# A change to a kernel

A Trainium2 kernel in raw Bass. Each change is traced through the code before it is run; then its result is given, and at the end why.

## The inputs

From the reference program:

~~~python
kernel_name = 'mk_xattn_seq_d4_seqx_r4_3291c4'
~~~

The reference program's inputs, by name, type and shape:

~~~text
x: float32 [16, 128, 256]
ctx_768: float32 [16, 128, 192]
mask_BxS2_if1: int32 [16, 128]
L0_xattn_ln1_g: float32 [256]
L0_xattn_ln1_b: float32 [256]
L0_xattn_a1_Wq: float32 [256, 1024]
L0_xattn_a1_Wk: float32 [256, 1024]
L0_xattn_a1_Wv: float32 [256, 1024]
L0_xattn_a1_Wo: float32 [1024, 256]
L0_xattn_a1_bo: float32 [256]
L0_xattn_ln2_g: float32 [256]
L0_xattn_ln2_b: float32 [256]
L0_xattn_a2_Wq: float32 [256, 1024]
L0_xattn_a2_Wk: float32 [192, 1024]
L0_xattn_a2_Wv: float32 [192, 1024]
L0_xattn_a2_Wo: float32 [1024, 256]
L0_xattn_a2_bo: float32 [256]
L0_xattn_ln3_g: float32 [256]
L0_xattn_ln3_b: float32 [256]
L0_xattn_ff_Wp: float32 [256, 2048]
L0_xattn_ff_bp: float32 [2048]
L0_xattn_ff_Wo: float32 [1024, 256]
L0_xattn_ff_bo: float32 [256]
L1_xattn_Wq: float32 [256, 2048]
L1_xattn_Wk: float32 [192, 2048]
L1_xattn_Wv: float32 [192, 2048]
L1_xattn_Wo: float32 [2048, 256]
L1_xattn_gamma: float32 [256]
L1_xattn_beta: float32 [256]
L2_xattn_Wq: float32 [256, 1024]
L2_xattn_Wk: float32 [192, 1024]
L2_xattn_Wv: float32 [192, 1024]
L2_xattn_Wo: float32 [1024, 256]
L2_xattn_bo: float32 [256]
L2_xattn_gamma: float32 [256]
L2_xattn_beta: float32 [256]
L3_xattn_Wq1: float32 [256, 1024]
L3_xattn_Wk1: float32 [256, 1024]
L3_xattn_Wv1: float32 [256, 1024]
L3_xattn_Wo1: float32 [1024, 256]
L3_xattn_bo1: float32 [256]
L3_xattn_Wq2: float32 [256, 1024]
L3_xattn_Wk2: float32 [192, 1024]
L3_xattn_Wv2: float32 [192, 1024]
L3_xattn_Wo2: float32 [1024, 256]
L3_xattn_bo2: float32 [256]
L3_xattn_Wp: float32 [256, 2048]
L3_xattn_bp: float32 [2048]
L3_xattn_W2: float32 [1024, 256]
L3_xattn_b2: float32 [256]
L3_xattn_g1: float32 [256]
L3_xattn_be1: float32 [256]
L3_xattn_g2: float32 [256]
L3_xattn_be2: float32 [256]
L3_xattn_g3: float32 [256]
L3_xattn_be3: float32 [256]
~~~

## The kernel

This version passes the check below. Parts that the changes do not touch are left out, as marked.

~~~python
from contextlib import ExitStack
import concourse.bass as bass
from concourse import mybir
ALU = mybir.AluOpType
ACT = mybir.ActivationFunctionType
F32 = mybir.dt.float32
F32R = mybir.dt.float32r
I32 = mybir.dt.int32
AX_X = mybir.AxisListType.X
P = 128
B = 16
D = 256
DC = 192
DB = DC - P
INNER = 1024
HD = 64
PAIRS = INNER // P
HID = 1024
H1 = 8
D1 = 256
GROUPS = B // 2
GT = 2 * P
# ... lines 23 to 25 left out
CH = 1024
SELF, CROSS, FF, L1 = "self", "cross", "ff", "l1"
KIND = [SELF, CROSS, FF, L1, CROSS, SELF, CROSS, FF]
LAST = len(KIND) - 1
L1PH = KIND.index(L1)
# ... lines 31 to 48 left out
V_SCALE = [1.0, 1.0, None, None, HD ** -0.5, 1.0, 1.0, None]
# ... lines 50 to 53 left out
PREP_USES = {SELF: 2, CROSS: 4, FF: 2, L1: 2}
# ... lines 55 to 58 left out
def attends(ph):
    return ph <= LAST and KIND[ph] in (SELF, CROSS)
LOOP = 2
# ... lines 62 to 64 left out
    after = later(ph, g, left, 1)
# ... lines 66 to 68 left out
        after = later(ph, g, left, 2)
# ... lines 70 to 72 left out
    after = later(ph, g, left, 1)
    return None if after[0] in (L1PH, LAST + 1) and left == 0 else after
# ... lines 75 to 87 left out
def body_uses(ph, left):
# ... lines 89 to 100 stand in the diff
    G_BASE.append(_n + opening_uses(_p))
    _n = G_BASE[-1] + (GROUPS - 2) * body_uses(_p, LOOP) + body_uses(_p, 1) + body_uses(_p, 0)
G_BASE.append(_n)
assert all(n % 2 == 0 for n in G_BASE)
def uses_before(ph, g):
    if isinstance(g, int) and g == GROUPS - 1:
        return G_BASE[ph] + (GROUPS - 2) * body_uses(ph, LOOP) + body_uses(ph, 1)
    return G_BASE[ph] + g * body_uses(ph, LOOP)
# ... lines 109 to 122 left out
def merges_before(ph, g):
    return 2 * norms_before(ph, 0 if KIND[ph] == L1 else g)
def build(nc, t, out):
    with ExitStack() as ctx:
        def sb(name, shape, dt=F32):
            return ctx.enter_context(nc.sbuf_tensor(name, shape, dt))
        def sem(name):
            return ctx.enter_context(nc.semaphore(name))
        X = sb("X", [P, B, D])
        XB = sb("XB", [P, 2, D])
        WAh, WAl = sb("WAh", [P, 6 * CH], F32R), sb("WAl", [P, 6 * CH], F32R)
        WBh, WBl = sb("WBh", [P, 2 * CH], F32R), sb("WBl", [P, 2 * CH], F32R)
        raw = sb("raw", [P, 8 * CH])
        big = sb("big", [P, 8 * CH])
        Oh, Ol = sb("Oh", [P, 2 * CH], F32R), sb("Ol", [P, 2 * CH], F32R)
        hTh, hTl = sb("hTh", [P, 2, GT], F32R), sb("hTl", [P, 2, GT], F32R)
        hTf = sb("hTf", [P, 2, GT])
        cRaw = sb("cRaw", [P, 2, 2 * P])
        cTh, cTl = sb("cTh", [P, 2, GT], F32R), sb("cTl", [P, 2, GT], F32R)
        Z = sb("Z", [P, 2, D])
        Pr = sb("Pr", [P, 4, 4 * P])
        PT = sb("PT", [P, 2, 4 * P])
        ident = sb("ident", [P, P])
# ... lines 146 to 158 left out
        V = big[:, 6 * CH:8 * CH].rearrange("p (b n) -> p b n", b=2)
# ... lines 160 to 164 left out
        R1, R2, R3 = sb("R1", [P, 2, D]), sb("R2", [P, 2, D]), sb("R3", [P, 2, D])
        mask_row = big[0:1, 24 * GT:24 * GT + B * P].bitcast(I32)
# ... lines 167 to 172 stand in the diff
        raw_v1 = big[:, 0:4 * CH].rearrange("p (c n) -> p c n", c=2)
        raw_o1 = big[:, 4 * CH:8 * CH].rearrange("p (c n) -> p c n", c=16)
        NA = 12 * P
        psS = [ctx.enter_context(nc.psum_tensor(f"psS{i}", [P, 512], F32)) for i in range(4)]
        psO = [ctx.enter_context(nc.psum_tensor(f"psO{i}", [P, 512], F32)) for i in range(2)]
        psG = [ctx.enter_context(nc.psum_tensor(f"psG{i}", [P, 512], F32)) for i in range(2)]
# ... lines 179 to 187 left out
        context_loaded = sem("context_loaded")
# ... lines 189 to 194 stand in the diff
        g_full = sem("g_full")
        m_full, merged = sem("m_full"), sem("merged")
        g_drained = [sem("g_drained0"), sem("g_drained1")]
        ln_step = sem("ln_step")
        z_ready = sem("z_ready")
# ... lines 200 to 205 left out
        ones_ready = sem("ones_ready")
# ... lines 207 to 221 left out
        post_done = sem("post_done")
        pre_turned, pre_q, pre_k = sem("pre_turned"), sem("pre_q"), sem("pre_k")
        pre_full, pre_hi, pre_lo = sem("pre_full"), sem("pre_hi"), sem("pre_lo")
# ... lines 225 to 255 left out
        def stacked(ph, c):
            return KIND[ph] == CROSS and c in (3, 5)
# ... lines 258 to 274 left out
        def chunk(c):
            return slice(c * CH, (c + 1) * CH)
        def opens(g):
# ... lines 278 to 285 stand in the diff
            body(ph, GROUPS - 1, 0)
        @block.sync
        def _(sp):
# ... lines 289 to 314 left out
            for n, ((to, src), loaded) in enumerate(zip(rows_of(0), first_loaded)):
                sp.dma_start(to, src).then_inc(loaded, 16)
                if n == 1:
                    sp.dma_start(X[:, 2:4, :], xs[:, 2:4, :]).then_inc(x_second_loaded, 16)
            sp.dma_start(X[:, 4:B, :], xs[:, 4:B, :]).then_inc(x_rest_loaded, 16)
# ... lines 320 to 325 stand in the diff
                        sp.wait_ge(wb_split, wb_due(ph, B_CHUNKS[ph]))
                    load_weights(ph + 1)
                if ph + 1 == L1PH:
                    sp.wait_ge(m_full, merges_before(ph, 0))
                    sp.dma_start(raw_v1[:, 0, :], t["L1_xattn_Wv"][0:P, :]).then_inc(big_loaded, 16)
                    sp.dma_start(raw_v1[0:DB, 1, :], t["L1_xattn_Wv"][P:DC, :]).then_inc(big_loaded, 16)
                    sp.dma_start(raw_o1, t["L1_xattn_Wo"].rearrange("(c p) n -> p c n", p=P)).then_inc(big_loaded, 16)
                if ph == L1PH:
                    load_context(ph, 0)
                    sp.wait_ge(pre_turned, H1)
# ... lines 336 to 342 stand in the diff
            pool.memset(ident[:, :], 0.0).then_inc(ident_ready, 1)
            pool.wait_ge(ident_ready, 1)
            pool.affine_select(out=ident[:, :], in_=ident[:, :], compare_op=ALU.not_equal, fill=1.0, base=0,
# ... lines 346 to 353 stand in the diff
                pool.wait_ge(rsum_ready, qb + i + 1)
                p4 = Pr[:, i % 4, :].rearrange("p (h n) -> p h n", h=4)
                pool.tensor_tensor(p4, p4, rsum[:, i % 4, :].unsqueeze(2).to_broadcast([P, 4, P]),
                                   ALU.mult).then_inc(p_ready, 1)
            def body(ph, g, left):
# ... lines 359 to 361 left out
                if KIND[ph] != L1:
# ... lines 363 to 369 stand in the diff
                    for m in range(8):
                        pool.wait_ge(gh_done, gh_due(ph, g, m + 1))
                        pool.tensor_tensor(Ol[:, m * GT:(m + 1) * GT], Uf[:, m % 4, :],
                                           Oh[:, m * GT:(m + 1) * GT].bitcast(F32), ALU.subtract).then_inc(gl_done, 1)
# ... lines 374 to 385 left out
        def _(act):
            act.dma_start(norm_cols[:, :, :, :], t["norm_columns"]).then_inc(norms_loaded, 16)
# ... lines 388 to 401 stand in the diff
                    return
                for c in range(2):
                    ins = act.activation(hTh[:, c, b * P:(b + 1) * P], ps[:, c * P:(c + 1) * P], ACT.Identity,
                                         scale=norm_cols[:, ph, 0, c:c + 1], bias=norm_cols[:, ph, 1, c:c + 1])
                ins.then_inc(x_turned, 1)
            def turn_c_batch(ph, b, use, k):
                ps = psG[k]
# ... lines 409 to 414 left out
            def turn_x(ph, g, first):
                for b in range(2):
                    turn_x_batch(ph, b, first[0] + b, (first[1] + b) % 2)
            def turn_c(ph, first):
                for b in range(2):
                    turn_c_batch(ph, b, first[0] + b, (first[1] + b) % 2)
            def exps(ph, g, i, scores):
                qb = quads_before(ph, g)
                act.wait_ge(max_ready, qb + i + 1)
                for h in range(4):
                    ins = act.activation(Pr[:, i % 4, h * P:(h + 1) * P], scores[:, h * P:(h + 1) * P], ACT.Exp,
                                         bias=negmax[:, i % 4, h:h + 1], accum_out=esum[:, i % 4, h:h + 1])
                ins.then_inc(exp_done, 1)
# ... lines 428 to 431 left out
            def drain_q(ph, u, use, k=0):
                act.wait_ge(g_full, use + 1)
                act.activation(Q[:, 2 * u:2 * u + 2, :], psG[k][:, :].rearrange("p (f n) -> p f n", f=2),
                               ACT.Copy, scale=Q_SCALE[ph]).then_inc(g_drained[k], 1)
            def round_b(ph, c):
                act.wait_ge(first_loaded[3] if ph == 0 else raw_loaded, 16 if ph == 0 else raw_due(ph))
                act.activation(WBh[:, chunk(c)], raw[:, chunk(6 + c)], ACT.Copy).then_inc(wb_rounded, 1)
            def drain_k(u, use):
                act.wait_ge(g_full, use + 1)
                act.activation(K[:, 2 * u:2 * u + 2, :], psG[1][:, :].rearrange("p (f n) -> p f n", f=2),
                               ACT.Copy).then_inc(g_drained[1], 1)
            def drain_v(ph, half, use):
                act.wait_ge(g_full, use + 1)
                act.activation(V[:, 1, half * 512:(half + 1) * 512], psG[1][:, :], ACT.Copy,
                               scale=V_SCALE[ph]).then_inc(g_drained[1], 1)
            def project(ph, use):
                for u in range(4):
# ... lines 449 to 451 left out
                    if ph and u != 1:
                        act.wait_ge(g_full, G_BASE[ph] - opening_uses(ph))
# ... lines 454 to 488 stand in the diff
                if not proj:
                    exps(ph, g, 5, psS[1])
                round_o(ph, g, 1)
# ... lines 492 to 498 stand in the diff
                    drain_k(3, ub + 7)
                    drain_v(proj[0], 0, ub + 9)
# ... lines 501 to 510 stand in the diff
                    drain_v(proj[0], 1, ub + 11)
                order = tail_order(nxt)
                for use, k in zip(order, ring_places(order)):
                    if use[0] in "XC":
                        turn = turn_x_batch if use[0] == "X" else turn_c_batch
# ... lines 516 to 523 stand in the diff
                if opens(g):
                    act.wait_ge(params_loaded, 16 * PARAMS)
                def gate(m):
# ... lines 527 to 529 left out
                    act.activation(GE[:, m % 4, :], hidden_ps[m % 4][:, GT:2 * GT], ACT.Gelu,
                                   bias=bias[:, 8 + m:9 + m]).then_inc(gelu_done, 1)
# ... lines 532 to 542 stand in the diff
                    turn_x(*nxt, (ub, 0))
            def reassociated(ph, g, left):
                nxt, ub, qb = prepared(ph, g, left), uses_before(ph, g), quads_before(ph, g)
# ... lines 546 to 566 left out
                if left:
                    drain_t(2, ub + at("T2"), 0)
                round_u(2)
                drain_turned(ph, g, 3)
# ... lines 571 to 576 stand in the diff
                if left:
                    turn_c_batch(ph, 0, ub + at("C0"), 1)
                    drain_t(4, ub + at("T4"), 0)
                    turn_c_batch(ph, 1, ub + at("C1"), 0)
                    drain_t(5, ub + at("T5"), 1)
                if left >= 2:
                    turn_x(*nxt, (ub + at("X0"), 0))
# ... lines 584 to 590 stand in the diff
                act.activation(PT[:, i % 2, :], psS[0][:, :], ACT.Copy).then_inc(pt_ready, 1)
            def drain_t(u, use, k):
                act.wait_ge(g_full, use + 1)
                act.activation(TT[:, 2 * u:2 * u + 2, :], psG[k][:, :].rearrange("p (m n) -> p m n", m=2),
                               ACT.Copy, scale=D1 ** -0.5).then_inc(g_drained[k], 1)
# ... lines 596 to 601 left out
            for c in range(4):
                act.wait_ge(first_loaded[c // 2], 16)
                round_chunk(0, c)
                if c == 1:
                    act.wait_ge(norms_loaded, 16)
                    turn_x(0, 0, (0, 0))
# ... lines 608 to 613 stand in the diff
                            act.wait_ge(pre_turned, n + 1)
                            if n >= 2:
                                act.wait_ge(pre_full, n - 1)
                            act.activation(Pr[:, 2 * s, :], psS[s][:, :], ACT.Copy).then_inc(pre_q, 1)
# ... lines 618 to 632 stand in the diff
            def moments_part(step, done, st, m, y, a, c, e, n):
# ... lines 634 to 662 left out
            def norm_part(ph, g, n):
# ... lines 664 to 673 left out
                else:
                    dve.wait_ge(ln_step, done + LN_STEPS)
                    for b in range(2):
                        dve.tensor_scalar(Z[:, b:b + 1, :], X[:, bass.ds(2 * g + b, 1), :], means[:, b:b + 1], rstd[:, 3, b:b + 1],
                                          ALU.subtract, ALU.mult).then_inc(z_ready, 1)
            def normalise_tokens(ph, g):
# ... lines 680 to 699 stand in the diff
                dve.wait_ge(c_turned, 2 * context_preps_before(ph, g) + b + 1)
# ... lines 701 to 706 left out
            def turn_x(ph, g, first):
                for b in range(2):
                    turn_x_batch(ph, g, b, first[0] + b, (first[1] + b) % 2)
            def turn_c(ph, g, first):
                for b in range(2):
                    turn_c_batch(ph, g, b, first[0] + b, (first[1] + b) % 2)
# ... lines 713 to 718 left out
            def score_maxima(ph, g, i):
                dve.wait_ge(s_full, quads_before(ph, g) + i + 1)
                ps = l1_ps[i % 3] if KIND[ph] == L1 else psS[i % 4]
                maxima(ph, g, i, ps[:, :].rearrange("p (h n) -> p h n", h=4))
            def reciprocals(ph, g, i):
                dve.wait_ge(exp_done, quads_before(ph, g) + i + 1)
                dve.reciprocal(rsum[:, i % 4, :], esum[:, i % 4, :]).then_inc(rsum_ready, 1)
            def drain_turned(ph, g, i):
                dve.wait_ge(t_full, quads_before(ph, g) + i + 1)
                dve.tensor_copy(PA[:, i % 4, :], psS[i % 4][:, :]).then_inc(pt_ready, 1)
            def low_o(ph, g, o):
                dve.wait_ge(o_rounded, o_before(ph, g) + o + 1)
                dve.tensor_tensor(o_parts(Ol, o), psO[o % 2][:, :].rearrange("p (b n) -> p b n", b=2),
                                  o_parts(Oh, o).bitcast(F32), ALU.subtract).then_inc(o_drained, 1)
            def residual(ph, g, b, sums=psO):
                dve.wait_ge(m_full, merges_before(ph, g) + b + 1)
                dve.wait_ge(xb_ready, norms_before(ph, g) + 1)
                dve.tensor_tensor(X[:, bass.ds(2 * g + b, 1), :], sums[b][:, 0:D].unsqueeze(1), XB[:, b:b + 1, :],
                                  ALU.add).then_inc(merged, 1)
            def own_writes(ph, g):
# ... lines 739 to 745 stand in the diff
            def drain_q(ph, u, use):
# ... lines 747 to 756 stand in the diff
                        norm_part(ph, 1, n)
# ... lines 758 to 766 left out
                drain_k(0, use + 4, 0)
                if ph:
                    low_chunk(ph, 5)
# ... lines 770 to 795 stand in the diff
                own_writes(ph, g)
                def norms(start, end):
                    if nxt:
                        for n in range(start, end):
                            norm_part(*nxt, n)
# ... lines 801 to 803 left out
                drain_turned(ph, g, 2)
                norms(3, 6)
# ... lines 806 to 846 stand in the diff
                    score_maxima(*proj, 0)
                    score_maxima(*proj, 1)
                    drain_v(proj[0], 1, ub + 10)
# ... lines 850 to 867 left out
            def mlp(ph, g, left):
                nxt, ub = prepared(ph, g, left), uses_before(ph, g)
                bias = hid_cols[:, list(HIDDEN_BIAS).index(ph), :]
# ... lines 871 to 884 stand in the diff
                if nxt:
                    turn_x(*nxt, (ub, 0))
                for b in range(2):
                    residual(ph, g, b)
            def reassociated(ph, g, left):
                nxt, ub, qb = prepared(ph, g, left), uses_before(ph, g), quads_before(ph, g)
# ... lines 891 to 911 left out
                def norms(start, end):
                    if nxt:
# ... lines 914 to 922 stand in the diff
                score_maxima(ph, g, 2)
# ... lines 924 to 930 left out
                reciprocals(ph, g, 3)
                if left:
# ... lines 933 to 951 stand in the diff
# ... lines 952 to 957 left out
            POST_PARTS = 17
# ... lines 959 to 985 left out
            def low_b(ph, c):
                dve.wait_ge(wb_rounded, wb_due(ph, c + 1))
                dve.tensor_tensor(WBl[:, chunk(c)], raw[:, chunk(6 + c)], WBh[:, chunk(c)].bitcast(F32),
# ... lines 989 to 998 stand in the diff
                low_chunk(0, c)
                if c == 1:
                    turn_x(0, 0, (0, 0))
            for ph in range(len(KIND)):
# ... lines 1003 to 1008 stand in the diff
                        if n >= 2:
                            dve.wait_ge(pre_full, n - 1)
                        dve.tensor_copy(Pr[:, 2 * s + 1, 0:2 * DC], psO[s][:, 0:2 * DC]).then_inc(pre_k, 1)
                        if n >= 2:
                            low_product(n - 2)
                    low_product(2 * H1 - 2)
# ... lines 1015 to 1027 stand in the diff
                    normalise_tokens(ph, 1)
# ... lines 1029 to 1041 stand in the diff
            def three(ps, lh, ll, rh, rl, start, stop):
# ... lines 1043 to 1047 left out
            def turn_x_batch(ph, g, b, k, free):
                free(k)
                pe.wait_ge(z_ready, 2 * (GROUPS * ph + g) + b + 1)
                for c in range(2):
                    ins = pe.transpose(psG[k % 2][:, c * P:(c + 1) * P], Z[:, b, c * P:(c + 1) * P], ident[:, :])
                ins.then_inc(g_full, 1)
            def turn_c_batch(ph, g, b, k, free):
                if b == 0:
                    pe.wait_ge(context_loaded, 32 * (context_preps_before(ph, g) + 1))
                free(k)
# ... lines 1058 to 1063 stand in the diff
            def turn_c(ph, g, first, free):
                for b in range(2):
                    turn_c_batch(ph, g, b, first + b, free)
            def turn_probabilities(ph, g, i):
                qb = quads_before(ph, g)
                ps = psS[0 if KIND[ph] == L1 else i % 4]
# ... lines 1070 to 1119 left out
            def attention(ph, g, left):
# ... lines 1121 to 1123 left out
                def free(k):
                    bank_free(ph, g, k)
# ... lines 1126 to 1168 left out
                if not proj:
# ... lines 1170 to 1184 left out
                    merge_quarter(3)
# ... lines 1186 to 1196 stand in the diff
                weigh(1)
# ... lines 1198 to 1217 left out
                def free(k):
                    bank_free(ph, g, k)
# ... lines 1220 to 1261 left out
            def reassociated(ph, g, left):
# ... lines 1263 to 1265 left out
                def free(k):
                    bank_free(ph, g, k)
# ... lines 1268 to 1307 left out
                next_tiles(2)
# ... lines 1309 to 1320 stand in the diff
                    turn_c_batch(ph, g + 1, 1, at("C1"), free)
# ... lines 1322 to 1328 left out
            def stream_by_a(u, k, free):
                free(k)
                for m in (2 * u, 2 * u + 1):
                    for c in range(2):
                        at = c * NA + m * P
                        ins = three(psG[k % 2][:, (m % 2) * GT:(m % 2 + 1) * GT], WAh[:, at:at + P], WAl[:, at:at + P],
                                    hTh[:, c, :], hTl[:, c, :], c == 0, c == 1)
                ins.then_inc(g_full, 1)
# ... lines 1337 to 1384 left out
            for ph in range(len(KIND)):
                if KIND[ph] == L1:
                    first = (G_BASE[ph] - opening_uses(ph)) // 2
# ... lines 1388 to 1408 stand in the diff
                        free(1)
                    for k in range(7):
                        project(ph, k % 4, k, free, k >= 4)
# ... lines 1412 to 1429 stand in the diff
    import concourse.bacc as bacc
# ... lines 1431 to 1448 left out
~~~

## The check

Each version is built for the chip and then run in the instruction-level simulator with its race detector on. The run must end, and the outputs must be finite and agree with the reference within bounds. A version can fail by a data race, a semaphore race, a deadlock, NaN or inf, wrong values, a read of memory that it has not written, or a refusal by the build. The simulator fills memory that was never written with NaN and refuses most reads of bytes that still belong to an earlier tile. The race detector takes semaphore waits and drains, with what follows from them, as order. Queue order serves between TensorE's matmuls and transposes, except in the row-tile case below; on another engine it does not order a compute instruction's write after an earlier compute instruction's read, whatever the distance. It also counts as data races, when nothing orders them, two engines on one PSUM bank and 32-partition quadrant, reads included; two matmuls from different row tiles of one tiling mode into one bank and quadrant; and two Pool instructions in which different Q7 cores both read or both write the same 16 partitions, the cores being counted from each operand's start partition. A wait on an engine's compute instruction covers its earlier compute instructions. Most reads of SBUF or PSUM bytes last written under another tensor's name are refused, padding included.

## Change 1, to the kernel above

~~~diff
--- before.py
+++ after.py
@@ -89,12 +89,12 @@
     if KIND[ph] == L1:
         return len(l1_order(left))
     return 12 * bool(projected(ph, 0, left)) + prep_uses(prepared(ph, 0, left))
+def context_uses(ph):
+    return 2 * (KIND[ph] == CROSS)
 def opening_uses(ph):
     if attends(ph) and not (ph and attends(ph - 1)):
-        return 12 + PREP_USES[KIND[ph]] + (PREP_USES[KIND[ph]] if ph == 0 else 0)
+        return 12 + context_uses(ph) + (PREP_USES[KIND[ph]] if ph == 0 else 0)
     return 12 if KIND[ph] == L1 else 0
-def opening_places(ph):
-    return (10, 12) if KIND[ph] == CROSS else (12, 10)
 G_BASE = []
 _n = 0
 for _p in range(LAST + 1):
@@ -167,6 +167,8 @@
         mask_tile = WBh[:, 12 * P:12 * P + GT]
         mask_added = mask_tile[0:1, :]
         ones_top = sb("ones_top", [P, P], F32R)
+        lower_minus = sb("lower_minus", [P, 1])
+        table_row = sb("table_row", [1, 2])
         U_hi, U_lo = (Oh, WBh), (Ol, WBl)
         raw_q1 = raw[:, 0:4 * CH].rearrange("p (c n) -> p c n", c=2)
         raw_k1 = raw[:, 4 * CH:8 * CH].rearrange("p (c n) -> p c n", c=2)
@@ -189,6 +191,9 @@
         mask_loaded = sem("mask_loaded")
         stored = sem("stored")
         ident_ready = sem("ident_ready")
+        sign_ready = sem("sign_ready")
+        second_full = sem("second_full")
+        second_split = sem("second_split")
         cb_zeroed = sem("cb_zeroed")
         wa_rounded, wa_split = sem("wa_rounded"), sem("wa_split")
         wb_rounded, wb_split = sem("wb_rounded"), sem("wb_split")
@@ -278,8 +283,9 @@
             return isinstance(g, int) and g == 0
         def opened(count):
             return not (isinstance(count, int) and count == 0)
-        def groups(eng, body, ph):
-            body(ph, 0, LOOP)
+        def groups(eng, body, ph, first=True):
+            if first:
+                body(ph, 0, LOOP)
             with eng.Fori(1, GROUPS - 2) as g:
                 body(ph, g, LOOP)
             body(ph, GROUPS - 2, 1)
@@ -320,6 +326,8 @@
             for ph in range(len(KIND)):
                 if attends(ph) and ph and not attends(ph - 1):
                     load_context(ph, 1)
+                if attends(ph):
+                    body(ph, 0, LOOP)
                 if ph < LAST and ph + 1 != L1PH + 1:
                     if KIND[ph] != L1:
                         sp.wait_ge(wa_split, wa_due(ph, A_CHUNKS[ph]))
@@ -336,7 +344,7 @@
                     load_weights(ph + 1)
                     sp.wait_ge(pre_full, 2 * H1)
                     sp.dma_start(mask_row, t["mask_BxS2_if1"].rearrange("b n -> (b n)").unsqueeze(0)).then_inc(mask_loaded, 16)
-                groups(sp, body, ph)
+                groups(sp, body, ph, not attends(ph))
             sp.wait_ge(stored, 16 * GROUPS)
         @block.gpsimd
         def _(pool):
@@ -346,8 +354,7 @@
                                pattern=[[-1, P]], channel_multiplier=1).then_inc(ident_ready, 1)
             def low_part(ph, c):
                 pool.wait_ge(wa_rounded, wa_due(ph, c + 1))
-                to, off = (WAh, WAl) if stacked(ph, c) else (WAl, WAh)
-                pool.tensor_tensor(to[:, chunk(c)], raw[:, chunk(c)], off[:, chunk(c)].bitcast(F32),
+                pool.tensor_tensor(WAl[:, chunk(c)], raw[:, chunk(c)], WAh[:, chunk(c)].bitcast(F32),
                                    ALU.subtract).then_inc(wa_split, 1)
             def normalise(ph, g, i):
                 qb = quads_before(ph, g)
@@ -363,7 +370,7 @@
                     if opened(merges_before(ph, g)):
                         pool.wait_ge(merged, merges_before(ph, g))
                     if ph == L1PH + 1:
-                        pool.wait_ge(post_done, B)
+                        pool.wait_ge(post_done, B if left == 0 else B - 2)
                     pool.tensor_tensor(XB[:, :, :], X[:, bass.ds(2 * g, 2), :],
                                        bo_rows[:, ph:ph + 1, :].to_broadcast([P, 2, D]), ALU.add).then_inc(xb_ready, 1)
                 if KIND[ph] == FF:
@@ -388,14 +395,16 @@
             act.dma_start(hid_cols[:, :, :], t["hidden_bias_columns"]).then_inc(params_loaded, 16)
             act.dma_start(bo_rows[:, :, :], t["bias_rows"].partition_broadcast(P)).then_inc(params_loaded, 16)
             def round_chunk(ph, c):
-                if stacked(ph, c):
-                    act.activation(WAl[0:DB, chunk(c)], raw[0:DB, chunk(c)], ACT.Copy, scale=0.0)
-                    act.activation(WAl[DB:P, chunk(c)], raw[DB:P, chunk(c)], ACT.Copy).then_inc(wa_rounded, 1)
-                else:
-                    act.activation(WAh[:, chunk(c)], raw[:, chunk(c)], ACT.Copy).then_inc(wa_rounded, 1)
+                to = WAl if stacked(ph, c) else WAh
+                act.activation(to[:, chunk(c)], raw[:, chunk(c)], ACT.Copy).then_inc(wa_rounded, 1)
+            def turn_second(ph):
+                for b in range(2):
+                    act.wait_ge(second_full, 2 * (ph > 0) + b + 1)
+                    x_part(ph, b, psO[b])
             def turn_x_batch(ph, b, use, k):
-                ps = psG[k]
                 act.wait_ge(g_full, use + 1)
+                x_part(ph, b, psG[k])
+            def x_part(ph, b, ps):
                 if KIND[ph] == L1:
                     act.activation(hTh[:, :, b * P:(b + 1) * P], ps[:, 0:GT].rearrange("p (c n) -> p c n", c=2),
                                    ACT.Copy).then_inc(x_turned, 1)
@@ -454,35 +463,44 @@
                         round_chunk(ph, 3 + (u + 1) // 2)
                     drain_q(ph, u, use + u, u % 2)
                 drain_k(1, use + 5)
+                if KIND[ph] == CROSS:
+                    turn_second(ph)
                 drain_k(3, use + 7)
-                exps(ph, 0, 0, psS[0])
-                drain_v(ph, 0, use + 9)
-                exps(ph, 0, 1, psS[1])
-                x_at, v_at = opening_places(ph)
+                for i in range(3):
+                    exps(ph, 0, i, psS[i])
                 if KIND[ph] == CROSS:
-                    turn_x(ph, 1, (use + x_at, 0))
-                    exps(ph, 0, 2, psS[2])
-                    drain_v(ph, 1, use + v_at + 1)
+                    drain_v(ph, 1, use + 11)
                     exps(ph, 0, 3, psS[3])
-                    turn_c(ph, (use + 14, 0))
+                    turn_c(ph, (use + 12, 0))
                 else:
-                    drain_v(ph, 1, use + v_at + 1)
-                    exps(ph, 0, 2, psS[2])
-                    turn_x(ph, 1, (use + x_at, 0))
                     exps(ph, 0, 3, psS[3])
+                    turn_second(ph)
+                    drain_v(ph, 1, use + 11)
             def attention(ph, g, left):
                 ub, proj, nxt = uses_before(ph, g), projected(ph, g, left), prepared(ph, g, left)
                 p0 = 12 if proj else 0
                 for u in range(2):
-                    if proj:
+                    if proj and opens(g):
+                        if u == 0:
+                            drain_q(proj[0], 0, ub)
+                            round_b(ph, 0)
+                            drain_k(0, ub + 1)
+                            round_b(ph, 1)
+                        else:
+                            drain_q(proj[0], 1, ub + 2)
+                            drain_k(1, ub + 3)
+                    elif proj and left == 0:
+                        if u == 0:
+                            drain_q(proj[0], 0, ub)
+                            round_chunk(ph + 1, 4)
+                            drain_k(0, ub + 1)
+                            round_chunk(ph + 1, 5)
+                        else:
+                            drain_q(proj[0], 1, ub + 2)
+                            drain_k(1, ub + 3)
+                    elif proj:
                         drain_q(proj[0], u, ub + 2 * u)
                         drain_k(u, ub + 2 * u + 1)
-                    if opens(g):
-                        round_b(ph, u)
-                    if left == 0 and attends(ph + 1):
-                        if u == 0:
-                            act.wait_ge(g_full, uses_before(ph, g))
-                        round_chunk(ph + 1, 4 + u)
                 if not proj:
                     exps(ph, g, 4, psS[0])
                 round_o(ph, g, 0)
@@ -492,7 +510,6 @@
                 if proj:
                     exps(ph, g, 4, psS[0])
                     exps(ph, g, 5, psS[1])
-                    drain_q(proj[0], 2, ub + 4)
                 exps(ph, g, 6, psS[2])
                 exps(ph, g, 7, psS[3])
                 if proj:
@@ -501,10 +518,14 @@
                 if left == 1:
                     act.wait_ge(raw_loaded, raw_due(ph + 1))
                     act.wait_ge(g_full, ub + 8)
-                    for c in range(3):
-                        round_chunk(ph + 1, c)
+                    round_chunk(ph + 1, 0)
+                    round_chunk(ph + 1, 1)
                 round_o(ph, g, 2)
+                if left == 1:
+                    round_chunk(ph + 1, 2)
                 round_o(ph, g, 3)
+                if left == 1:
+                    round_chunk(ph + 1, 3)
                 if proj:
                     exps(*proj, 0, psS[0])
                     exps(*proj, 1, psS[1])
@@ -516,8 +537,6 @@
                         turn(nxt[0], int(use[1]), ub + p0 + k, k % 2)
                     if use in ("X0", "X1") and proj:
                         exps(*proj, 2 + int(use[1]), psS[2 + int(use[1])])
-                if left == 1:
-                    round_chunk(ph + 1, 3)
             def mlp(ph, g, left):
                 nxt, ub = prepared(ph, g, left), uses_before(ph, g)
                 bias = hid_cols[:, list(HIDDEN_BIAS).index(ph), :]
@@ -532,11 +551,15 @@
                 def round_hidden(m):
                     act.wait_ge(hidden_done, gh_due(ph, g, m + 1))
                     act.activation(Oh[:, m * GT:(m + 1) * GT], Uf[:, m % 4, :], ACT.Copy).then_inc(gh_done, 1)
+                if opens(g):
+                    act.wait_ge(ident_ready, 2)
+                    act.activation(table_row[:, 0:1], ident[0:1, 0:1], ACT.Gelu)
+                    act.wait_ge(m_full, merges_before(ph, 0))
+                    round_b(ph, 0)
+                    round_b(ph, 1)
                 gate(0)
                 for m in range(1, 8):
                     gate(m)
-                    if opens(g) and m in (1, 2):
-                        round_b(ph, m - 1)
                     round_hidden(m - 1)
                 round_hidden(7)
                 if nxt:
@@ -571,6 +594,7 @@
                 if left == 0:
                     for c in range(3):
                         round_chunk(ph + 1, c)
+                    turn_x_batch(nxt[0], 0, ub + at("X0"), 1)
                 if left:
                     drain_t(3, ub + at("T3"), 0)
                 round_u(3)
@@ -584,7 +608,7 @@
                 if left:
                     exps(ph, g + 1, 0, l1_ps[0])
                 if left == 0:
-                    turn_x(*nxt, (ub + at("X0"), 1))
+                    turn_x_batch(nxt[0], 1, ub + at("X1"), 0)
                     turn_c(nxt[0], (ub + at("C0"), 0))
             def drain_turned(ph, g, i):
                 act.wait_ge(t_full, quads_before(ph, g) + i + 1)
@@ -608,6 +632,7 @@
             for ph in range(len(KIND)):
                 if KIND[ph] == L1:
                     act.wait_ge(m_full, merges_before(ph, 0))
+                    turn_x(ph, 0, (G_BASE[ph] - 12, 0))
                     for n in range(2 * H1):
                         s = n % 2
                         if n < H1:
@@ -618,15 +643,15 @@
                         if n >= 1:
                             round_product(n - 1)
                     round_product(2 * H1 - 1)
-                    turn_x(ph, 0, (G_BASE[ph] - 12, 0))
-                    turn_c(ph, (G_BASE[ph] - 10, 0))
-                    for u in range(6):
+                    for u in range(2):
+                        drain_t(u, G_BASE[ph] - 10 + u, u)
+                    turn_c(ph, (G_BASE[ph] - 8, 0))
+                    for u in range(2, 6):
                         drain_t(u, G_BASE[ph] - 8 + u, u % 2)
                     turn_x(ph, 1, (G_BASE[ph] - 2, 0))
                     exps(ph, 0, 0, l1_ps[0])
                 if attends(ph) and opening_uses(ph):
-                    prep = PREP_USES[KIND[ph]]
-                    project(ph, G_BASE[ph] - prep - 12)
+                    project(ph, G_BASE[ph] - context_uses(ph) - 12)
                 groups(act, bodies[KIND[ph]], ph)
         @block.vector
         def _(dve):
@@ -680,20 +705,24 @@
                 for n in range(NORM_PARTS):
                     norm_part(ph, g, n)
             def turn_x_batch(ph, g, b, use, k):
+                dve.wait_ge(g_full, use + 1)
+                x_low(ph, g, b, psG[k]).then_inc(g_drained[k], 1)
+            def turn_second(ph, b):
+                dve.wait_ge(second_full, 2 * (ph > 0) + b + 1)
+                x_low(ph, 1, b, psO[b]).then_inc(second_split, 1)
+            def x_low(ph, g, b, ps):
                 r, done = 2 * (GROUPS * ph + g), 4 * norms_before(ph, g)
-                ps, cols = psG[k], slice(b * P, (b + 1) * P)
-                dve.wait_ge(g_full, use + 1)
+                cols = slice(b * P, (b + 1) * P)
                 dve.wait_ge(x_turned, r + b + 1)
                 if KIND[ph] == L1:
-                    dve.tensor_tensor(hTl[:, :, cols], ps[:, 0:GT].rearrange("p (c n) -> p c n", c=2),
-                                      hTh[:, :, cols].bitcast(F32), ALU.subtract).then_inc(g_drained[k], 1)
-                    return
+                    return dve.tensor_tensor(hTl[:, :, cols], ps[:, 0:GT].rearrange("p (c n) -> p c n", c=2),
+                                             hTh[:, :, cols].bitcast(F32), ALU.subtract)
                 for c in range(2):
                     dve.tensor_scalar(hTf[:, c, cols], ps[:, c * P:(c + 1) * P], norm_cols[:, ph, 0, c:c + 1],
                                       norm_cols[:, ph, 1, c:c + 1], ALU.mult, ALU.add).then_inc(turn_step, 1)
                 dve.wait_ge(turn_step, done + 2 * b + 2)
-                dve.tensor_tensor(hTl[:, :, cols], hTf[:, :, cols], hTh[:, :, cols].bitcast(F32),
-                                  ALU.subtract).then_inc(g_drained[k], 1)
+                return dve.tensor_tensor(hTl[:, :, cols], hTf[:, :, cols], hTh[:, :, cols].bitcast(F32),
+                                         ALU.subtract)
             def turn_c_batch(ph, g, b, use, k):
                 ps, cols = psG[k], slice(b * P, (b + 1) * P)
                 dve.wait_ge(g_full, use + 1)
@@ -739,7 +768,7 @@
                 if opened(merges_before(ph, g)):
                     dve.wait_ge(merged, merges_before(ph, g))
                 if ph == L1PH + 1:
-                    dve.wait_ge(post_done, B)
+                    dve.wait_ge(post_done, B - 2 if opens(g) else B)
             def drain_k(u, use, k=1):
                 dve.wait_ge(g_full, use + 1)
                 dve.tensor_copy(K[:, 2 * u:2 * u + 2, :], psG[k][:, :].rearrange("p (f n) -> p f n", f=2)).then_inc(g_drained[k], 1)
@@ -747,10 +776,10 @@
                 dve.wait_ge(g_full, use + 1)
                 dve.tensor_scalar(Q[:, 2 * u:2 * u + 2, :], psG[0][:, :].rearrange("p (f n) -> p f n", f=2), Q_SCALE[ph], None,
                                   ALU.mult).then_inc(g_drained[0], 1)
-            def drain_v(ph, half, use):
+            def drain_v(ph, half, use, b=0):
                 dve.wait_ge(g_full, use + 1)
-                dve.tensor_scalar(V[:, 0, half * 512:(half + 1) * 512], psG[0][:, :], V_SCALE[ph], None,
-                                  ALU.mult).then_inc(g_drained[0], 1)
+                dve.tensor_scalar(V[:, b, half * 512:(half + 1) * 512], psG[b][:, :], V_SCALE[ph], None,
+                                  ALU.mult).then_inc(g_drained[b], 1)
             def project(ph, use):
                 def norms(start, end):
                     for n in range(start, end):
@@ -770,26 +799,27 @@
                 norms(8, 12)
                 drain_k(2, use + 6, 0)
                 norms(12, NORM_PARTS)
-                score_maxima(ph, 0, 0)
-                score_maxima(ph, 0, 1)
+                for i in range(4):
+                    score_maxima(ph, 0, i)
                 drain_v(ph, 0, use + 8)
-                score_maxima(ph, 0, 2)
-                score_maxima(ph, 0, 3)
                 reciprocals(ph, 0, 0)
-                x_at, v_at = opening_places(ph)
                 if KIND[ph] == CROSS:
-                    turn_x(ph, 1, (use + x_at, 0))
+                    turn_second(ph, 0)
+                    drain_v(ph, 0, use + 9, 1)
                     reciprocals(ph, 0, 1)
-                    drain_v(ph, 1, use + v_at)
+                    turn_second(ph, 1)
+                    drain_v(ph, 1, use + 10)
                     reciprocals(ph, 0, 2)
                     reciprocals(ph, 0, 3)
-                    turn_c(ph, 1, (use + 14, 0))
+                    turn_c(ph, 1, (use + 12, 0))
                 else:
-                    drain_v(ph, 1, use + v_at)
+                    drain_v(ph, 0, use + 9, 1)
                     reciprocals(ph, 0, 1)
-                    turn_x(ph, 1, (use + x_at, 0))
+                    drain_v(ph, 1, use + 10)
                     reciprocals(ph, 0, 2)
                     reciprocals(ph, 0, 3)
+                    turn_second(ph, 0)
+                    turn_second(ph, 1)
             def attention(ph, g, left):
                 ub, proj, nxt = uses_before(ph, g), projected(ph, g, left), prepared(ph, g, left)
                 p0 = 12 if proj else 0
@@ -806,41 +836,46 @@
                 drain_turned(ph, g, 3)
                 if left == 0 and attends(ph + 1):
                     low_chunk(ph + 1, 4)
-                    norms(6, 9)
-                    low_chunk(ph + 1, 5)
-                    norms(9, NORM_PARTS)
+                if ph == L1PH + 1 and opens(g):
+                    for n in range(POST_PARTS):
+                        post_part(GROUPS - 1, n)
+                        norms(6 + n, min(7 + n, NORM_PARTS))
                 else:
                     norms(6, NORM_PARTS)
-                if proj:
-                    low_o(ph, g, 0)
-                    low_o(ph, g, 1)
                 for i in range(4, 8):
                     score_maxima(ph, g, i)
-                reciprocals(ph, g, 4)
                 if proj:
+                    drain_q(proj[0], 2, ub + 4)
+                    reciprocals(ph, g, 4)
                     drain_k(2, ub + 5)
+                    reciprocals(ph, g, 5)
+                    if left == 0 and attends(ph + 1):
+                        low_chunk(ph + 1, 5)
+                    low_o(ph, g, 0)
+                    reciprocals(ph, g, 6)
+                    drain_q(proj[0], 3, ub + 6)
+                    drain_turned(ph, g, 4)
+                    reciprocals(ph, g, 7)
+                    low_o(ph, g, 1)
+                    if opens(g):
+                        low_b(ph, 0)
+                    drain_turned(ph, g, 5)
+                    drain_v(proj[0], 0, ub + 8)
+                    drain_turned(ph, g, 6)
+                    drain_turned(ph, g, 7)
+                    if opens(g):
+                        low_b(ph, 1)
                 else:
+                    reciprocals(ph, g, 4)
                     low_o(ph, g, 0)
                     drain_turned(ph, g, 4)
-                reciprocals(ph, g, 5)
-                if proj:
-                    drain_q(proj[0], 3, ub + 6)
-                    drain_turned(ph, g, 4)
-                else:
+                    reciprocals(ph, g, 5)
                     low_o(ph, g, 1)
                     drain_turned(ph, g, 5)
-                reciprocals(ph, g, 6)
-                if opens(g):
-                    low_b(ph, 0)
-                if proj:
-                    drain_turned(ph, g, 5)
-                reciprocals(ph, g, 7)
-                if proj:
-                    drain_v(proj[0], 0, ub + 8)
-                drain_turned(ph, g, 6)
-                drain_turned(ph, g, 7)
-                if opens(g):
-                    low_b(ph, 1)
+                    reciprocals(ph, g, 6)
+                    reciprocals(ph, g, 7)
+                    drain_turned(ph, g, 6)
+                    drain_turned(ph, g, 7)
                 low_o(ph, g, 2)
                 low_o(ph, g, 3)
                 if proj:
@@ -871,14 +906,15 @@
                 if opens(g):
                     dve.wait_ge(params_loaded, 16 * PARAMS)
                 own_writes(ph, g)
+                if opens(g):
+                    low_b(ph, 0)
+                    low_b(ph, 1)
                 for m in range(8):
                     dve.wait_ge(gelu_done, gh_due(ph, g, m + 1))
                     if m >= 4:
                         dve.wait_ge(gl_done, gh_due(ph, g, m - 3))
                     dve.scalar_tensor_tensor(Uf[:, m % 4, :], hidden_ps[m % 4][:, 0:GT], bias[:, m:m + 1], GE[:, m % 4, :],
                                              ALU.add, ALU.mult).then_inc(hidden_done, 1)
-                    if opens(g) and m in (3, 5):
-                        low_b(ph, m // 4)
                     if nxt:
                         for n in range(3 * m, min(3 * m + 3, NORM_PARTS)):
                             norm_part(*nxt, n)
@@ -914,9 +950,11 @@
                         for n in range(start, end):
                             norm_part(*nxt, n)
                 def last_norm(start, end):
-                    if not opens(g):
-                        for n in range(start, end):
+                    for n in range(start, end):
+                        if not opens(g):
                             post_part(g - 1, n)
+                        if left == 0:
+                            norms(n, min(n + 1, NORM_PARTS))
                 reciprocals(ph, g, 0)
                 score_maxima(ph, g, 1)
                 last_norm(0, 3)
@@ -933,19 +971,23 @@
                     write_mask(g + 1)
                 low_u(1)
                 last_norm(9, POST_PARTS)
-                if left == 0:
-                    dve.wait_ge(post_done, B - 2)
-                norms(0, 6)
+                if left:
+                    norms(0, 6)
                 low_u(2)
-                norms(6, 16)
+                if left:
+                    norms(6, 16)
+                else:
+                    low_chunk(ph + 1, 0)
+                    low_chunk(ph + 1, 1)
                 add_stream(0)
-                low_u(3)
                 if left:
+                    low_u(3)
                     turn_c_batch(ph, g + 1, 0, ub + at("C0"), 1)
                 else:
-                    turn_x(*nxt, (ub + at("X0"), 1))
-                    for c in range(3):
-                        low_chunk(ph + 1, c)
+                    turn_x_batch(*nxt, 0, ub + at("X0"), 1)
+                    low_u(3)
+                    turn_x_batch(*nxt, 1, ub + at("X1"), 0)
+                    low_chunk(ph + 1, 2)
                 add_stream(1)
                 if left:
                     turn_c_batch(ph, g + 1, 1, ub + at("C1"), 0)
@@ -989,10 +1031,16 @@
                                   ALU.subtract).then_inc(wb_split, 1)
             def low_chunk(ph, c):
                 dve.wait_ge(wa_rounded, wa_due(ph, c + 1))
-                to, off = (WAh, WAl) if stacked(ph, c) else (WAl, WAh)
-                dve.tensor_tensor(to[:, chunk(c)], raw[:, chunk(c)], off[:, chunk(c)].bitcast(F32),
-                                  ALU.subtract).then_inc(wa_split, 1)
+                if stacked(ph, c):
+                    dve.wait_ge(sign_ready, 2)
+                    dve.scalar_tensor_tensor(WAh[:, chunk(c)], WAl[:, chunk(c)].bitcast(F32), lower_minus[:, 0:1],
+                                             raw[:, chunk(c)], ALU.mult, ALU.add).then_inc(wa_split, 1)
+                else:
+                    dve.tensor_tensor(WAl[:, chunk(c)], raw[:, chunk(c)], WAh[:, chunk(c)].bitcast(F32),
+                                      ALU.subtract).then_inc(wa_split, 1)
             bodies = {SELF: attention, CROSS: attention, FF: mlp, L1: reassociated}
+            dve.memset(lower_minus[0:DB, :], 0.0).then_inc(sign_ready, 1)
+            dve.memset(lower_minus[DB:P, :], -1.0).then_inc(sign_ready, 1)
             dve.wait_ge(x_loaded, 16)
             normalise_tokens(0, 0)
             for c in range(4):
@@ -1003,6 +1051,12 @@
                 if KIND[ph] == L1:
                     dve.wait_ge(merged, merges_before(ph, 0))
                     normalise_tokens(ph, 0)
+                    turn_x(ph, 0, (G_BASE[ph] - 12, 0))
+                    dve.wait_ge(ident_ready, 2)
+                    dve.memset(ones_top[:, :].bitcast(F32), 0.0).then_inc(ones_ready, 1)
+                    dve.memset(mask_tile.bitcast(F32), 0.0).then_inc(ones_ready, 1)
+                    dve.wait_ge(ones_ready, 2)
+                    dve.tensor_scalar(ones_top[0:1, :], ident[0:1, :], 0.0, 1.0, ALU.mult, ALU.add).then_inc(ones_ready, 1)
                     for n in range(2 * H1):
                         s = n % 2
                         dve.wait_ge(pre_turned, n + 1)
@@ -1015,13 +1069,7 @@
                     low_product(2 * H1 - 1)
                     dve.memset(cB[0:DB, :, 1, :], 0.0).then_inc(cb_zeroed, 1)
                     dve.memset(cB[DB:P, :, 0, :], 0.0).then_inc(cb_zeroed, 1)
-                    dve.wait_ge(ident_ready, 2)
-                    dve.memset(ones_top[:, :].bitcast(F32), 0.0).then_inc(ones_ready, 1)
-                    dve.memset(mask_tile.bitcast(F32), 0.0).then_inc(ones_ready, 1)
-                    dve.wait_ge(ones_ready, 2)
-                    dve.tensor_scalar(ones_top[0:1, :], ident[0:1, :], 0.0, 1.0, ALU.mult, ALU.add).then_inc(ones_ready, 1)
-                    turn_x(ph, 0, (G_BASE[ph] - 12, 0))
-                    turn_c(ph, 0, (G_BASE[ph] - 10, 0))
+                    turn_c(ph, 0, (G_BASE[ph] - 8, 0))
                     copy_context(0)
                     dve.wait_ge(mask_loaded, 16)
                     write_mask(0)
@@ -1029,13 +1077,9 @@
                     turn_x(ph, 1, (G_BASE[ph] - 2, 0))
                     score_maxima(ph, 0, 0)
                 if attends(ph) and opening_uses(ph):
-                    prep = PREP_USES[KIND[ph]]
-                    project(ph, G_BASE[ph] - prep - 12)
+                    project(ph, G_BASE[ph] - context_uses(ph) - 12)
                     if ph == 0:
                         dve.wait_ge(x_rest_loaded, 16)
-                    if ph == L1PH + 1:
-                        for n in range(POST_PARTS):
-                            post_part(GROUPS - 1, n)
                 groups(dve, bodies[KIND[ph]], ph)
         @block.tensor
         def _(pe):
@@ -1058,6 +1102,12 @@
                 for c in range(2):
                     ins = pe.transpose(psG[k % 2][:, c * P:(c + 1) * P], cRaw[:, b, c * P:(c + 1) * P], ident[:, :])
                 ins.then_inc(g_full, 1)
+            def turn_second(ph):
+                for b in range(2):
+                    pe.wait_ge(z_ready, 2 * (GROUPS * ph + 1) + b + 1)
+                    for c in range(2):
+                        ins = pe.transpose(psO[b][:, c * P:(c + 1) * P], Z[:, b, c * P:(c + 1) * P], ident[:, :])
+                    ins.then_inc(second_full, 1)
             def turn_x(ph, g, first, free):
                 for b in range(2):
                     turn_x_batch(ph, g, b, first + b, free)
@@ -1186,11 +1236,18 @@
                     return
                 turn_probabilities(ph, g, 0)
                 turn_probabilities(ph, g, 1)
+                if ph == 0 and opens(g):
+                    turn_probabilities(ph, g, 2)
+                    turn_probabilities(ph, g, 3)
+                if opens(g) and opening_uses(ph):
+                    pe.wait_ge(second_split, 2 * (ph > 0) + 2)
                 pe.wait_ge(g_drained[1], hb - (KIND[proj[0]] == CROSS))
                 piece(0)
-                turn_probabilities(ph, g, 2)
+                if not (ph == 0 and opens(g)):
+                    turn_probabilities(ph, g, 2)
                 piece(1)
-                turn_probabilities(ph, g, 3)
+                if not (ph == 0 and opens(g)):
+                    turn_probabilities(ph, g, 3)
                 piece(2)
                 piece(3)
                 weigh(0)
@@ -1309,12 +1366,14 @@
                 weigh(2)
                 turn_probabilities(ph, g, 3)
                 merge(0)
+                if left == 0:
+                    turn_x_batch(*nxt, 0, at("X0"), free)
                 next_tiles(3)
                 weigh(3)
                 if left:
                     turn_c_batch(ph, g + 1, 0, at("C0"), free)
                 else:
-                    turn_x(*nxt, at("X0"), free)
+                    turn_x_batch(*nxt, 1, at("X1"), free)
                 next_tiles(4)
                 merge(1)
                 if left:
@@ -1388,21 +1447,24 @@
                     for k in (0, 1):
                         pe.wait_ge(g_drained[k], first)
                     pe.wait_ge(merged, merges_before(ph, 0))
+                    turn_x(ph, 0, 0, lambda k: None)
+                    for k in (0, 1):
+                        pe.wait_ge(g_drained[k], first + 1)
                     products_of_weights()
-                    pe.wait_ge(pre_lo, 2 * H1)
-                    turn_x(ph, 0, 0, lambda k: None)
                     def free(k):
                         pe.wait_ge(g_drained[k % 2], first + k // 2)
-                    turn_c(ph, 0, 2, free)
-                    free(3)
-                    for u in range(6):
+                    for u in range(2):
+                        pe.wait_ge(pre_lo, 2 * H1 - 1 + u)
+                        stream_by_a(u, 2 + u, free)
+                    turn_c(ph, 0, 4, free)
+                    for u in range(2, 6):
                         stream_by_a(u, 4 + u, free)
                     turn_x(ph, 1, 10, free)
                     pe.wait_ge(cb_zeroed, 2)
                     pe.wait_ge(ones_ready, 3)
                     context_scores(0, 0)
                 if attends(ph) and opening_uses(ph):
-                    first = (G_BASE[ph] - PREP_USES[KIND[ph]] - 12) // 2
+                    first = (G_BASE[ph] - context_uses(ph) - 12) // 2
                     def free(k):
                         pe.wait_ge(g_drained[k % 2], first + k // 2)
                     if ph == 0:
@@ -1412,18 +1474,15 @@
                     for k in range(2):
                         pe.wait_ge(g_drained[k], first + 3)
                     scores(ph, 0, 0)
+                    if KIND[ph] == CROSS:
+                        turn_second(ph)
                     project(ph, 3, 7, free, True)
-                    for b in range(2):
-                        values(ph, b, 0, 8 + b, free)
-                    x_at, v_at = opening_places(ph)
+                    for k in range(8, 12):
+                        values(ph, k % 2, (k - 8) // 2, k, free)
                     if KIND[ph] == CROSS:
-                        turn_x(ph, 1, x_at, free)
-                    for b in range(2):
-                        values(ph, b, 1, v_at + b, free)
-                    if KIND[ph] == CROSS:
-                        turn_c(ph, 1, 14, free)
+                        turn_c(ph, 1, 12, free)
                     else:
-                        turn_x(ph, 1, x_at, free)
+                        turn_second(ph)
                 groups(pe, bodies[KIND[ph]], ph)
 def kernel(**inputs):
     import numpy as np
~~~

### Trace

1. Inventory in diff order.
- `opening_uses` becomes 12 + `context_uses(ph)`; `opening_places` goes.
- New tensors `lower_minus` [P,1] and `table_row` [1,2]; new semaphores `sign_ready`, `second_full`, `second_split`.
- `groups` gains `first`; SP runs `body(ph, 0, LOOP)` before the next weight load.
- Pool: `low_part` loses its stacked form; the `post_done` wait becomes B-2 except in the last group.
- ACT: `round_chunk` writes all of WAl when stacked. `turn_second` reads psO. Drains and rounds move. A Gelu on `ident` is added. L1 is reordered.
- DVE: `turn_second`/`x_low`, `drain_v(..., b)`, `drain_q(2)`. Moved `low_o`, `low_b`, `post_part` and norms. `low_chunk` uses `scalar_tensor_tensor`.
- PE: `turn_second` into psO, `values` for uses 8 to 11, the L1 opening, X0/X1 split around `weigh(3)`.

2. Use counts. Openings occur where a phase attends and its predecessor does not: ph 0 (SELF) and ph 4 (CROSS). For ph 0, `opening_uses` is 12+0+2 = 14, so `G_BASE[0]` is 14 and `project` starts at use 2. PE has `first` = (14-0-12)//2 = 1. The first turn occupied uses 0 and 1, one per bank, so this agrees. For ph 4 it is 14: Q at 0–3, K at 4–7, V at 8–11, context at 12–13. PE calls `turn_c(ph, 1, 12, free)`; ACT and DVE use `use + 12`. All agree and stay even.

3. V drains. PE calls `values(ph, k % 2, (k - 8) // 2, k, free)`: use 8 is b0 half 0, use 9 b1 half 0, use 10 b0 half 1, use 11 b1 half 1. DVE drains 8, then 9 by `drain_v(ph, 0, use + 9, 1)` into `V[:, 1]` from psG[1], then 10. ACT drains 11 into `V[:, 1]`. Could the mixed increments of `g_drained[1]` satisfy a wait out of order? Use 9 is written only after ACT drained 7, and 11 only after DVE drained 9, so they are chained.

4. `turn_second` in psO and hTh. Is group 0's hTh still being read? In CROSS, PE turns after Q (k 0–3), before `project(ph, 3, 7, free, True)`, a K use fed by the context. In SELF it turns after all values. ACT writes hTh only after `second_full`, so the older reads are complete. Counts are b+1 for ph 0 and 2+b+1 for ph 4, and there are only these two openings. Later psO writes follow `pe.wait_ge(second_split, 2 * (ph > 0) + 2)`; DVE increments that after `x_turned`, so ACT's read is covered too. Earlier psO use in L1 precedes the DVE residual work, which precedes `z_ready` for group 1.

5. Deadlock in the ph 4 opening. ACT waits for `second_full` before `drain_k(3)`. PE needs only Z of group 1, finished by `norms(12, NORM_PARTS)` on DVE before its four `score_maxima`. `drain_k(2)` precedes that norm. Use 9 needs ACT's `drain_k(3)`, which needs PE's use 7 and comes after the turn. No cycle appears. `score_maxima` 0–3 depend on `scores(ph, 0, 0)`; its body is unseen, but PE prints no other score call in the opening, and the old code needed the same four there.

6. L1 opening. Uses run X 0–1, stream 2–3, context 4–5, streams 6–9, X 10–11. ACT drains `G_BASE-10+u` for u 0,1, context at -8, then -8+u, which is -6 for u=2. They match. PE waits `first + 1` on both banks before `products_of_weights`, and `pre_lo` at 15+u before stream u. If product n lies in psG[n%2], stream 0 waits for product 14 and stream 1 for product 15. The products' bodies are left out; the printed waits are consistent with this placement. `mask_tile` is zeroed earlier, after `merged`, so old WBh reads are over; it begins at 12*P = 1536, beyond 8 heads of 192.

7. L1 end, left 0. X0 keeps bank 1 and X1 bank 0, with C0 on 0. `l1_order` is left out; banks 1,0,…,0 fit an order with one use before X0 and one between X1 and C0, as the two `add_stream` calls would give. PE does `merge(0)`, X0, `weigh(3)`, X1, later `merge(1)`. DVE has `add_stream(0)`, X0, `low_u(3)`, X1, `add_stream(1)`; ACT has chunks, X0, `round_u(3)`, then X1. The three orders agree. Norm pieces are interleaved for n up to 16; the old code covered 0–16, so none is lost.

8. `post_part(GROUPS - 1, n)` moved into attention of ph 4, g 0. `own_writes` there waits B-2 = 14, reached by posts of groups 0–6. Pool reads X up to batch 13 in groups 0–6 with 14, and waits 16 in the last. DVE waits 16 from g 1. The pieces' scratch is hidden; `moments_part` takes its step semaphore and tensors as arguments.

9. Attention, steady part. The moved DVE `drain_q(2)` follows `score_maxima` 7, so the older reads of Q are complete. `low_chunk(ph + 1, 5)` follows `drain_k(2)`; ACT rounds chunk 5 after `drain_k(0, ub + 1)`, stronger than the removed wait on `uses_before`. With left 1, chunks 2 and 3 follow `g_full` ub+8. PE's order between pieces and `weigh` after `weigh(1)` is left out, so lateness of `low_o(0)` cannot be tied to a cycle.

10. MLP. ACT waits for `m_full` at `merges_before(ph, 0)` before `round_b`; DVE's `low_b` follows `own_writes`. WBh and WBl readers are therefore done. The Gelu reads `ident` after `ident_ready` 2, and nothing reads `table_row`.

11. Stacked split. ACT now fills WAl with the rounded value on 128 partitions; before, rows 0:64 were zero. DVE computes WAl * `lower_minus` + raw: raw on rows 0:64, raw - WAl on 64:128. WAh therefore keeps its former meaning. The scalar is a legal [P,1] fp32, written by memsets from partitions 0 and 64 and waited for by `sign_ready` 2. Does any matmul need zero in WAl's upper rows? `project` and `values` are left out; if they restrict the WAl term to rows DB:P, the rows are unread. Likewise Pool's `low_part` is right only if its hidden callers never pass stacked 3 or 5; printed DVE calls take 5. No printed line shows a failure.

12. SP order. `body(ph, 0, LOOP)` before `load_weights` delays the raw load only; nothing in group 0 needs ph+1's weights.

13. Forecast: a pass. The riskiest new access is the psO turn, closed by `second_split` before `piece(0)`. The remaining doubt is the non-zero upper half of WAl, which would give wrong values, then a cycle from the later `low_o`.

Verdict before the run: it passes the check (chance of passing: 66 in 100).

### Result

The version passed the check. It also gave the right result on a Trainium2 chip.

## Why change 1 passed

A near version failed with a data race:

~~~text
RaceCondition: Serialization hazard (Pool instruction with Q7 core 4 writing SBUF partitions 64-79 then Pool instruction with Q7 core 0 writing SBUF partitions 64-79): the earlier instruction is Pool instruction #7 and engine Pool is only synchronized with Pool instructions through #5 when the current instruction issues; two Q7 cores both reading, or both writing, the same 16 SBUF partitions at the same time can corrupt data and hang the Pool engine (seen on trn2 hardware). Make the Pool engine wait for the earlier instruction's completion before it issues the current one.
Earlier instruction:
[cut]
~~~

From that version to this one:

~~~diff
--- before.py
+++ after.py
@@ -353,6 +353,4 @@
             pool.affine_select(out=ident[:, :], in_=ident[:, :], compare_op=ALU.not_equal, fill=1.0, base=0,
                                pattern=[[-1, P]], channel_multiplier=1).then_inc(ident_ready, 1)
-            pool.memset(lower_minus[0:DB, :], 0.0).then_inc(sign_ready, 1)
-            pool.memset(lower_minus[DB:P, :], -1.0).then_inc(sign_ready, 1)
             def low_part(ph, c):
                 pool.wait_ge(wa_rounded, wa_due(ph, c + 1))
@@ -1042,4 +1040,6 @@
                                       ALU.subtract).then_inc(wa_split, 1)
             bodies = {SELF: attention, CROSS: attention, FF: mlp, L1: reassociated}
+            dve.memset(lower_minus[0:DB, :], 0.0).then_inc(sign_ready, 1)
+            dve.memset(lower_minus[DB:P, :], -1.0).then_inc(sign_ready, 1)
             dve.wait_ge(x_loaded, 16)
             normalise_tokens(0, 0)
~~~

The easiest place to break was filling the new `lower_minus`, which takes two writes, one starting at partition 0 and one at `DB` = 64. In this version both are Vector memsets, `dve.memset(lower_minus[0:DB, :], 0.0)` and `dve.memset(lower_minus[DB:P, :], -1.0)`. No Q7 core takes part, their partitions are disjoint, and `dve.wait_ge(sign_ready, 2)` stands before `low_chunk` reads the scalar.

The near version issued the same memsets on Pool, directly after `affine_select` over all 128 partitions of `ident`. Cores are counted from the operand's start: core 4 of a 128-partition instruction writes 64-79, and core 0 of a memset starting at 64 also writes 64-79. No Pool wait lies between them. The message gives exactly those two cores. It does not name the pair; likely it is `affine_select` and the second memset, since the first memset covers only cores 0 to 3. Different tensors do not help, because the hazard concerns cores and partitions.

The deciding rule comes from the check and the message; the GPSIMD page of the Trainium skill adds that consecutive Pool instructions are no barrier between cores. The remaining printed Pool compute operands take all 128 partitions, from partition 0. The arithmetic also holds: the upper half yields raw, the lower half raw minus the rounded value. This version also gave the right result on the chip.

The trace in hindsight. The forecast was right. Step 11 came closest: it checked that `lower_minus` is written from partitions 0 and 64 and waited for by `sign_ready`, but did not ask why Vector rather than Pool issues those memsets, the point the near run exposes.

Step 7 is false in "the old code covered 0–16": the printed calls `norms(0, 6)` and `norms(6, 16)` cover 0 to 15.

The pass settles for this check the doubts over the non-zero upper half of WAl, the hidden Pool callers and the later `low_o`. Steps 4 (earlier psO use), 6 (product banks), 7 (`l1_order`), 9 and 11 rested partly on left-out lines; step 7's extra uses were a guess.

To carry over. When a change fills a tensor in partition halves, check which engine issues the writes: on Pool, a write starting at partition 64 right after an instruction that writes all 128 partitions needs a wait on that instruction or an explicit drain, because core 0 and core 4 then both write partitions 64-79.
